# A change to a kernel

A Trainium2 kernel in raw Bass. Each change is traced through the code before it is run; then its result is given, and at the end why.

## The inputs

From the reference program:

~~~python
kernel_name = 'mk_flamingo_gated_d2_seqx_r4_4d8f2a'
~~~

The reference program's inputs, by name, type and shape:

~~~text
x: float32 [8, 256, 256]
ctx_1024: float32 [8, 256, 256]
g_xattn: float32 [2]
g_ffn: float32 [2]
L0_xattn_Wq: float32 [256, 256]
L0_xattn_bq: float32 [256]
L0_xattn_Wk: float32 [256, 256]
L0_xattn_bk: float32 [256]
L0_xattn_Wv: float32 [256, 256]
L0_xattn_bv: float32 [256]
L0_xattn_Wo: float32 [256, 256]
L0_xattn_bo: float32 [256]
L0_ffn_slot_init: float32 [64, 256]
L0_ffn_slot_scale: float32 [64, 1]
L0_ffn_w1: float32 [128, 512]
L0_ffn_b1: float32 [128]
L0_ffn_w2: float32 [64, 128]
L0_ffn_b2: float32 [64]
L0_ffn_gru_wih: float32 [768, 256]
L0_ffn_gru_whh: float32 [768, 256]
L0_ffn_gru_bih: float32 [768]
L0_ffn_gru_bhh: float32 [768]
L0_ffn_wv: float32 [256, 256]
L0_ffn_bv: float32 [256]
L0_ffn_wo: float32 [256, 256]
L0_ffn_bo: float32 [256]
L0_ffn_tau: float32 [1]
L1_xattn_gamma_media: float32 [256]
L1_xattn_beta_media: float32 [256]
L1_xattn_gamma_lat: float32 [256]
L1_xattn_beta_lat: float32 [256]
L1_xattn_Wq: float32 [256, 1024]
L1_xattn_bq: float32 [1024]
L1_xattn_Wkv: float32 [256, 2048]
L1_xattn_bkv: float32 [2048]
L1_xattn_Wo: float32 [1024, 256]
L1_xattn_bo: float32 [256]
L1_ffn_clip_x: float32 [1]
L1_ffn_clip_down: float32 [1]
L1_ffn_w_gate: float32 [704, 256]
L1_ffn_w_up: float32 [704, 256]
L1_ffn_w_down: float32 [256, 704]
~~~

## The kernel

This version passes the check below. Parts that the changes do not touch are left out, as marked.

~~~python
from contextlib import ExitStack
import numpy as np
import concourse.bass as bass
import concourse.mybir as mybir
ALU = mybir.AluOpType
ACT = mybir.ActivationFunctionType
AX_X = mybir.AxisListType.X
F32 = mybir.dt.float32
F32R = mybir.dt.float32r
BF16 = mybir.dt.bfloat16
I8 = mybir.dt.int8
P = 128
B, T, D = 8, 256, 256
NT = B * T // P
TT = T // P
DC = D // P
# ... lines 17 to 19 left out
HP = 2
# ... lines 21 to 23 left out
NS, HID = 64, 128
TOPK = 8
NPAIR = B // 2
# ... lines 27 to 31 left out
INNER = H1 * DH
KEYS = 2 * T
KT = KEYS // P
# ... lines 35 to 38 left out
CH = 512
QMAX = 127.0
def wait(eng, sem, count):
    if isinstance(count, int) and count <= 0:
        return
    eng.wait_ge(sem, count)
# ... lines 45 to 48 left out
def flat(ap):
    return ap.rearrange("p a d -> p (a d)")
def tiles(x_sb, n):
    return flat(x_sb[:, bass.ds(n * TT, TT), :])
# ... lines 53 to 59 stand in the diff
        pb = lambda name, shape, dt=F32: ctx.enter_context(nc.psum_tensor(name, shape, dt))
        sem = lambda name: sems.append(nc.alloc_semaphore(name)) or sems[-1]
        w_raw = slot["whhT"].rearrange("p (a c n) -> p a c n", a=3, c=DC)
        part = lambda t, lo, n: flat(shared[t][:, :, :])[:, lo:lo + n]
        w_hi, w_lo = (part(1, 1536 * i, 1536).rearrange("p (a c n) -> p a c n", a=3, c=DC) for i in range(2))
        wo = sb("a_wo", [P, DC, D])
        bkq = sb("a_bkq", [P, 2, DC])
        bv_col = sb("a_bv_col", [P, DC])
        bv_wide = sb("a_bv_wide", [P, DC, P])
        bo = sb("a_bo", [P, D])
        minus_half4 = sb("a_minus_half", [P, 4])
        minus_half = minus_half4[:, 0:TT]
        ctx_in = slot["ctx"].rearrange("p (t d) -> p t d", t=TT)
        stats = sb("a_stats", [P, TT, 6])
        moments = sb("a_moments", [P, TT, 2])
        var_eps = sb("a_var_eps", [P, TT])
        rstd = sb("a_rstd", [P, TT])
        xn = slot["woT"].rearrange("p (t d) -> p t d", t=TT)
# ... lines 78 to 80 left out
        k_stack = (shared[2][:, :, :, :].rearrange("p a c n -> p (a c n)").rearrange("p (r t) -> p r t", r=NR), sb("a_k_stack", [P, NR, T], F32R)[:, :, :])
        q_stack = sb("a_q_stack", [P, 2, NR, T], F32R)
        v_ones = sb("a_v_ones", [P, 2, TT, H0, VW])
        neg_max = sb("a_neg_max", [P, 2, TT, HP, 2])
        max_parts = sb("a_max_parts", [P, 2, TT, P], F32R)
        shift = part(1, 4352, 512).rearrange("p (a n) -> p a n", a=2)
        probsT = sb("a_probsT", [P, 2, HG, TT, T])
        oT = sb("a_oT", [P, 2, H0 // HG, T])
        r_sum = sb("a_r_sum", [P, TT, H0])
# ... lines 90 to 95 stand in the diff
        slot_stats = sb("a_slot_stats", [P, NT, 6])
        pS = pb("a_pS", [P, HP, TT, T])
        pT = pb("a_pT", [P, HP, TT, T])
        pO = pb("a_pO", [P, 2, T])
# ... lines 100 to 106 stand in the diff
                   dve_passed pool_passed sp_passed""".split()
        s = {k: sem("a_" + k) for k in names}
        w1, w2, wih, whh, wv_s, wo_s = (gru[k] for k in ("w1", "w2", "wih", "whh", "wv", "wo"))
        N_SMALL = 12
        SLOT_BANKS = (pK, pV)
        TURNS = [(slot["w1T"], [w1[:, c * P:(c + 1) * P] for c in range(2 * DC)])]
        for dst, src, rows in ((slot["wihT"], wih, 6), (whhT, whh, 6), (woT, wo_s, DC)):
# ... lines 114 to 120 left out
        HALF = 2 * 3 * HP * DMA
# ... lines 122 to 139 left out
        def _(sp):
            later = lambda n: not isinstance(n, int) or n > 0
            x_view = a["x"].rearrange("b (t p) d -> p (b t) d", p=P)
            def load_ctx(n):
                if later(n):
                    pause(sp, s["cT"], n, s["sp_passed"])
                sp.dma_start(ctx_in[:, :, :], a["ctx_1024"][bass.ds(n, 1), :, :].rearrange("a (t p) d -> p (a t) d", p=P)).then_inc(s["ctx"], DMA)
# ... lines 147 to 158 left out
            def load_x(n):
                pause(sp, s["stats"], n, s["sp_passed"])
                sp.dma_start(x_sb[:, bass.ds(TT * n, TT), :], a["x"][bass.ds(n, 1), :, :].rearrange("a (t p) d -> p (a t) d", p=P)).then_inc(s["x"], DMA)
# ... lines 162 to 171 left out
            sp.dma_start(x_sb[:, 0:TT, :], x_view[:, 0:TT, :]).then_inc(s["x0"], DMA)
            sp.dma_start(w_raw[:, 1, :, :], a["L0_xattn_Wk"].rearrange("(c p) n -> p c n", p=P)).then_inc(s["load_k"], DMA)
            sp.dma_start(w_raw[:, 0, :, :], a["L0_xattn_Wq"].rearrange("(c p) n -> p c n", p=P)).then_inc(s["load_q"], DMA)
            for i, name in enumerate(("L0_xattn_bk", "L0_xattn_bq")):
                for j in range(DC):
                    sp.dma_start(bkq[:, i, j:j + 1], a[name][j * P:(j + 1) * P].rearrange("(r e d) -> e d r", e=HP, d=DK), allow_slow_non_contiguous=True).then_inc(s["load_b"], DMA)
            load_ctx(1)
            sp.dma_start(x_sb[:, TT:2 * TT, :], x_view[:, TT:2 * TT, :]).then_inc(s["x1"], DMA)
            sp.dma_start(w_raw[:, 2, :, :], a["L0_xattn_Wv"].rearrange("(c p) n -> p c n", p=P)).then_inc(s["load_v"], DMA)
            sp.dma_start(bv_col[:, :], a["L0_xattn_bv"].rearrange("(c p) -> p c", p=P), allow_slow_non_contiguous=True).then_inc(s["load_v"], DMA)
            sp.dma_start(gates[:, 0:2], a["g_xattn"].partition_broadcast(P)).then_inc(s["load_g"], DMA)
            sp.dma_start(gates[:, 2:4], a["g_ffn"].partition_broadcast(P)).then_inc(s["load_g"], DMA)
            first_stacks()
            load_ctx(2)
            sp.dma_start(x_sb[:, 2 * TT:3 * TT, :], x_view[:, 2 * TT:3 * TT, :]).then_inc(s["x2"], DMA)
            stacks(1, 1, False)
            sp.dma_start(bo[:, :], a["L0_xattn_bo"].partition_broadcast(P)).then_inc(s["load_o"], DMA)
            sp.dma_start(wo[:, :, :], a["L0_xattn_Wo"].rearrange("(c p) n -> p c n", p=P)).then_inc(s["load_o"], DMA)
            for name, dst in (("L0_ffn_w1", gru["w1"]), ("L0_ffn_w2", gru["w2"])):
                sp.dma_start(dst[:, :], a[name]).then_inc(s["next"], DMA)
            for i in range(2):
# ... lines 193 to 195 left out
                sp.dma_start(wih[:, bass.ds(3 * i, 3), :], a["L0_ffn_gru_wih"].rearrange("(r p) d -> p r d", p=P)[:, bass.ds(3 * i, 3), :]).then_inc(s["next"], DMA)
# ... lines 197 to 199 left out
                sp.dma_start(whh[:, bass.ds(3 * i, 3), :], a["L0_ffn_gru_whh"].rearrange("(r p) d -> p r d", p=P)[:, bass.ds(3 * i, 3), :]).then_inc(s["next"], DMA)
# ... lines 201 to 241 left out
                nc.gpsimd.tensor_tensor(rstd[:, :], var_eps[:, :], minus_half[:, :], ALU.pow).then_inc(s["rstd"], 1)
# ... lines 243 to 279 left out
                nc.gpsimd.tensor_tensor(slot["rstd"][:, t4], slot["var_eps"][:, t4], minus_half4[:, :], ALU.pow).then_inc(s["slot_rstd"], 1)
# ... lines 281 to 285 left out
        def _(act):
# ... lines 287 to 299 left out
            def high(n, projected, parts, bank, bias, done):
# ... lines 301 to 303 left out
                if isinstance(n, int) and n == 2:
                    act.wait_ge(s["first_k"], 6 * DMA)
                    act.wait_ge(s["first_q"], 2 * DMA)
# ... lines 307 to 313 left out
            def exps(n, G, r):
                wait(act, s["PV"], G - 1)
                for e in range(HP):
                    act.wait_ge(s["ST"], 2 * n + e + 1)
                    nc.scalar.activation(probsT[:, r // 2 % 2, 2 * (r % 2) + e, :, :], pT[:, e, :, :], ACT.Exp).then_inc(s["exp"], 1)
            def shift_out(b, g):
# ... lines 320 to 322 left out
                nc.scalar.copy(shift[:, buf, :], pO[:, 1, :]).then_inc(s["shift"], 1)
# ... lines 324 to 329 left out
            def group_out(b, par, g, turned):
# ... lines 331 to 333 left out
                nc.scalar.copy(oT[:, par, g, :], pO[:, 0, :]).then_inc(s["oT"], 1)
            def onT_out(m):
                act.wait_ge(s["onT"], m + 1)
                nc.scalar.copy(oT_norm[:, :], pP[:, :]).then_inc(s["onT_sb"], 1)
            def weight_out(i):
# ... lines 339 to 343 left out
                nc.scalar.copy(dst, bank[:, 0:len(source) * P]).then_inc(s["wT_act"], 1)
# ... lines 345 to 369 left out
            act.wait_ge(s["load_k"], DMA)
            weights_hi(1, "wk")
            act.wait_ge(s["load_q"], DMA)
            nc.scalar.mul(w_raw[:, 0, :, :], w_raw[:, 0, :, :], DK ** -0.5).then_inc(s["scale"], 1)
            act.wait_ge(s["scale"], 1)
            weights_hi(0, "wq")
            act.wait_ge(s["load_b"], 4 * DMA)
            nc.scalar.mul(bkq[:, 1, :], bkq[:, 1, :], DK ** -0.5).then_inc(s["bias"], 1)
            act.wait_ge(s["bias"], 1)
# ... lines 379 to 381 left out
            act.wait_ge(s["load_v"], 2 * DMA)
            nc.scalar.copy(w_hi[:, 2, :, :], w_raw[:, 2, :, :]).then_inc(s["wv"], 1)
            q_high(0, 0, pV)
            act.wait_ge(s["ones"], 1)
            v_out(0, 0, pO[:, :, :].rearrange("p a t -> p (a t)"))
            xnT_hi(1, flat(pT[:, 1, :, :]))
            k_high(1, 1, pP)
            q_high(1, 1, pK)
            act.wait_ge(s["load_g"], 2 * DMA)
            nc.scalar.activation(gates[:, :], gates[:, :], ACT.Tanh).then_inc(s["gate"], 1)
# ... lines 392 to 395 left out
            weight_out(NTURN - 2)
            weight_out(NTURN - 1)
            for t in range(TT):
# ... lines 399 to 404 stand in the diff
                dve.wait_ge(s[done], 1)
                for c, j in COLUMNS:
                    last = nc.vector.tensor_tensor(by_place(w_lo[:, i, :, :])[:, c, j, :, :, :], by_head(w_raw[:, i, :, :])[:, c, j, :, :, :],
                                                   by_place(w_hi[:, i, :, :])[:, c, j, :, :, :].bitcast(F32), ALU.subtract)
                last.then_inc(s[done], 1)
            def norm_stats(n):
                if isinstance(n, int) and n < 3:
                    dve.wait_ge(s[("x0", "x1", "x2")[n]], DMA)
                else:
                    pause(dve, s["x"], DMA * n - 2 * DMA, s["dve_passed"])
                for t in range(TT):
                    last = nc.vector.bn_stats(stats[:, t, :], x_sb[:, bass.ds(TT * n + t, 1), :].rearrange("p a d -> p (a d)"))
                last.then_inc(s["stats"], 1)
            def norm_moments(n):
                pause(dve, s["stats"], n + 1, s["dve_passed"])
                for t in range(TT):
                    last = nc.vector.bn_aggr(moments[:, t, :], stats[:, t, :])
                last.then_inc(s["moments"], 1)
                dve.wait_ge(s["moments"], n + 1)
                wait(dve, s["rstd"], n)
                nc.vector.tensor_scalar(var_eps[:, :], moments[:, :, 1], EPS, None, ALU.add).then_inc(s["var"], 1)
            def norm_apply(n):
                dve.wait_ge(s["rstd"], n + 1)
                wait(dve, s["xT"], n)
# ... lines 429 to 431 left out
                last.then_inc(s["xn"], 1)
# ... lines 433 to 448 left out
            def pair_max(n, G, r):
                wait(dve, s["parts"], 2 * G - 2)
                for e in range(HP):
                    dve.wait_ge(s["S"], 2 * n + e + 1)
                    nc.vector.tensor_reduce(neg_max[:, r // 2 % 2, :, e, r % 2], pS[:, e, :, :], AX_X, ALU.max, negate=True).then_inc(s["max"], 1)
# ... lines 454 to 460 left out
            def out_bias(m):
                dve.wait_ge(s["wo"], m + 1)
                if isinstance(m, int) and m == 0:
                    dve.wait_ge(s["bo"], 1)
                wait(dve, s["res"], m)
                nc.vector.tensor_tensor(out_b[:, :, :], pP[:, :].rearrange("p (t d) -> p t d", d=D),
                                        bo[:, None, :].broadcast_to([P, TT, D]), ALU.add).then_inc(s["ob"], 1)
            def bias_out():
                dve.wait_ge(s["bvo"], 1)
                nc.vector.tensor_tensor(bo[:, :], pP[:, 0:D], bo[:, :], ALU.add).then_inc(s["bo"], 1)
            def residual(m):
                dve.wait_ge(s["ob"], m + 1)
                nc.vector.scalar_tensor_tensor(out=tiles(x_sb, m), in0=flat(out_b[:, :, :]), scalar=gates[:, 0:1],
                                               in1=tiles(x_sb, m), op0=ALU.mult, op1=ALU.add).then_inc(s["res"], 1)
            def weight_out(i):
                dst, source = TURNS[i]
                dve.wait_ge(s["wT"], i + 1)
                nc.vector.tensor_copy(dst, pV[:, 0:len(source) * P]).then_inc(s["wT_dve"], 1)
# ... lines 479 to 483 left out
            def slot_norm(p):
# ... lines 485 to 489 left out
                nc.vector.tensor_scalar(slot["var_eps"][:, 4 * p:4 * p + 4], slot["moments"][:, 4 * p:4 * p + 4, 1], EPS, None, ALU.add).then_inc(s["slot_var"], 1)
            def slot_apply(p):
                dve.wait_ge(s["slot_rstd"], p + 1)
                for i in range(4 * p, 4 * p + 4):
                    last = nc.vector.tensor_scalar(xn1[:, i, 0:D], x_sb[:, i, :], slot["moments"][:, i, 0:1], slot["rstd"][:, i:i + 1], ALU.subtract, ALU.mult)
                last.then_inc(s["slot_xn"], 1)
# ... lines 496 to 515 left out
                nc.vector.tensor_tensor(out_b[:, t, :], out_bank(t)[:, 0:D], bo[:, :], ALU.add).then_inc(s["ob"], 1)
# ... lines 517 to 590 left out
            nc.vector.tensor_tensor(w_lo[:, 2, :, :], w_raw[:, 2, :, :], w_hi[:, 2, :, :].bitcast(F32), ALU.subtract).then_inc(s["wv"], 1)
# ... lines 592 to 594 left out
            nc.vector.tensor_copy(bv_wide[:, :, :], bv_col[:, :, None].broadcast_to([P, DC, P])).then_inc(s["bvw"], 1)
# ... lines 596 to 610 left out
            nc.vector.scalar_tensor_tensor(out=slot["bias1"], in0=bias_bank, scalar=1.0 / NS, in1=slot["b1"],
                                           op0=ALU.mult, op1=ALU.add).then_inc(s["bias1"], 1)
# ... lines 613 to 616 left out
        def _(pe):
# ... lines 618 to 657 left out
            def scores(b, par, r):
# ... lines 659 to 665 left out
                for e in range(HP):
                    rows = slice(64 * e, 64 * e + 3 * DK)
                    wait(pe, s["max"], 2 * n - HP + e + 1)
# ... lines 669 to 672 left out
            def shifted_scores(b, par, r):
# ... lines 674 to 676 left out
                for e in range(HP):
                    rows = slice(64 * e, 64 * e + 3 * DK + 2)
                    wait(pe, s["exp"], 2 * n - HP + e + 1)
# ... lines 680 to 700 left out
            def fold_bias():
                pe.wait_ge(s["bvw"], 1)
                pe.wait_ge(s["load_o"], 2 * DMA)
                for c in range(DC):
                    last = nc.tensor.matmul(pP[:, 0:D], bv_wide[:, c, :], wo[:, c, :], start=(c == 0), stop=(c == DC - 1))
                last.then_inc(s["bvo"], 1)
            def turn_out(m, par, t):
                if t == 0 and isinstance(m, int) and m == 0:
                    pe.wait_ge(s["bo"], 1)
                if t == 0:
                    pe.wait_ge(s["oT"], 4 * m + 4)
                    wait(pe, s["ob"], m)
# ... lines 713 to 720 left out
            def out_project(m):
                pe.wait_ge(s["onT_sb"], m + 1)
                if isinstance(m, int) and m == 0:
                    pe.wait_ge(s["load_o"], 2 * DMA)
# ... lines 725 to 729 left out
            def weight_turn(i):
                dst, source = TURNS[i]
                if i == 0:
                    pe.wait_ge(s["next"], 8 * DMA)
# ... lines 734 to 744 left out
            def slot_bias():
                pe.wait_ge(s["mean"], 1)
                pe.wait_ge(s["max"], HP * NR * B)
                for c in range(DC):
                    last = nc.tensor.matmul(bias_bank, slot["w1T"][:, (DC + c) * HID:(DC + c + 1) * HID], slot["mean_s"][:, c:c + 1], start=(c == 0), stop=(c == DC - 1))
                last.then_inc(s["c1"], 1)
            def last_turn_out(t):
                if t == 0:
                    pe.wait_ge(s["oT"], 4 * B)
                    pe.wait_ge(s["max"], HP * NR * B)
# ... lines 755 to 761 left out
                last.then_inc(s["onT"], 1)
            def last_out_project(t):
                pe.wait_ge(s["onT_sb"], B + t)
                for c in range(DC):
# ... lines 766 to 771 stand in the diff
                    if r + AHEAD < NR:
                        scores(b, par, r + AHEAD)
                    if r == 0:
                        group(b - 1, 1 - par, 3)
# ... lines 776 to 826 left out
            pe.wait_ge(s["wk"], 2)
# ... lines 828 to 830 left out
            pe.wait_ge(s["wq"], 2)
            project_q(0, pV, (s["cT_lo"], 1))
            pe.wait_ge(s["wv"], 2)
# ... lines 834 to 846 left out
            pe.wait_ge(s["units"], 2 * HP * DMA)
# ... lines 848 to 852 left out
            last_turn_out(1)
            weight_turn(NTURN - 1)
            slot_bias()
            last_turn_norm(0)
# ... lines 857 to 865 stand in the diff
        pb = lambda name, shape, dt=F32: ctx.enter_context(nc.psum_tensor(name, shape, dt))
        sem = lambda name: sems.append(nc.alloc_semaphore(name)) or sems[-1]
        w1T, w2T, wihT, wvo, bvo = (slot[k] for k in ("w1T", "w2T", "wihT", "wvo", "bvo"))
        b2, bih, hs, gh_rz, gh_n, tau, bias1 = (slot[k] for k in ("b2", "bih", "hs", "gh_rz", "gh_n", "tau", "bias1"))
        whhT, woT, wv = (slot[k] for k in ("whhT", "woT", "wv"))
# ... lines 871 to 877 stand in the diff
        hT = sb("b_hT", [P, 2, 512])
        lm = sb("b_lm", [P, NT, 2, NS])
        top = sb("b_top", [P, NT, TOPK])
# ... lines 881 to 885 left out
        alpha = sb("b_alpha", [P, NPAIR, TT, 2, NS])
        wsum = sb("b_wsum", [P, NPAIR])
        r_wsum = sb("b_r_wsum", [P, NPAIR])
# ... lines 889 to 892 left out
        turned = sb("b_turned", [P, NPAIR, 512])
        rz = xT[:, :, :, :].rearrange("p a c n -> p (a c) n")
        gi = hT[:, :, :].rearrange("p a (b n) -> p (a b) n", n=D)
        cand = gi
        kvn = lm[:, 0:NT // 2, :, :].rearrange("p (t b) c n -> p t (b c n)", t=KT)
        kvf = rz
        diff = ex_top[:, :, :].rearrange("p (a b) n -> p a (b n)", a=NPAIR)
        snew = ex[:, 0:NT // 2, :, :].rearrange("p (a b) c n -> p a (b c n)", a=NPAIR)
# ... lines 901 to 907 stand in the diff
        s = {k: sem("b_" + k) for k in names}
        CHUNKS = [(lo, lo + 512) for lo in range(0, 3 * INNER, 512)]
        block = ctx.enter_context(nc.Block())
        @block.sync
        def _(sp):
            sp.dma_start(raw1[:, :, 0:INNER], a["L1_xattn_Wq"].rearrange("(c p) n -> p c n", p=P)).then_inc(s["raw"], DMA)
            sp.dma_start(raw1[:, :, INNER:2 * INNER], a["L1_xattn_Wkv"][:, 0:INNER].rearrange("(c p) n -> p c n", p=P)).then_inc(s["raw"], DMA)
            for c in range(DC):
                sp.dma_start(raw_v[c], a["L1_xattn_Wkv"][c * P:(c + 1) * P, INNER:2 * INNER]).then_inc(s["raw_v"], DMA)
            sp.dma_start(clips[:, 0:1], a["L1_ffn_clip_x"].partition_broadcast(P)).then_inc(s["load_c"], DMA)
            sp.dma_start(clips[:, 1:2], a["L1_ffn_clip_down"].partition_broadcast(P)).then_inc(s["load_c"], DMA)
            sp.dma_start(ctx_in[:, :, :], a["ctx_1024"][0, :, :].rearrange("(t p) d -> p t d", p=P)).then_inc(s["ctx"], DMA)
            column = dict(allow_slow_non_contiguous=True)
            for dst, name in ((cols["gamma"][:, 0, :], "gamma_media"), (cols["gamma"][:, 1, :], "gamma_lat"), (cols["beta"][:, 0, :], "beta_media"), (cols["beta"][:, 1, :], "beta_lat")):
                sp.dma_start(dst, a["L1_xattn_" + name].rearrange("(c p) -> p c", p=P), **column).then_inc(s["cols"], DMA)
            sp.dma_start(cols["bq"][:, :], a["L1_xattn_bq"].rearrange("(h p) -> p h", p=P), **column).then_inc(s["cols"], DMA)
            sp.dma_start(cols["bk"][:, :], a["L1_xattn_bkv"][0:INNER].rearrange("(h p) -> p h", p=P), **column).then_inc(s["cols"], DMA)
            sp.dma_start(cols["bv"][:, :], a["L1_xattn_bkv"][INNER:2 * INNER].rearrange("(h p) -> p h", p=P), **column).then_inc(s["cols"], DMA)
            sp.wait_ge(s["cols"], 7 * DMA)
# ... lines 927 to 933 stand in the diff
            t4 = slice(NT - 4, NT)
            pool.wait_ge(s["var"], 1)
            nc.gpsimd.tensor_tensor(rstd[:, t4], var_eps[:, t4], minus_half[:, :], ALU.pow).then_inc(s["rstd"], 1)
            for i in range(3):
                pool.wait_ge(s["c_var"], i + 1)
# ... lines 939 to 950 stand in the diff
            def gelu(p):
                act.wait_ge(s["h"], p + 1)
                if p >= 2:
                    act.wait_ge(s["logits"], p - 1)
                nc.scalar.activation(hT[:, p % 2, :], ps[:, 4 + p % 2, :], ACT.Gelu, bias=bias1[:, 0:1]).then_inc(s["hT"], 1)
            def exps(p):
                act.wait_ge(s["negtop"], p + 1)
                for i in range(4 * p, 4 * p + 4):
                    last = nc.scalar.activation(ex[:, i, :, :], lm[:, i, :, :], ACT.Exp, bias=neg_top[:, i:i + 1], scale=tau[:, 3:4])
                last.then_inc(s["ex"], 1)
            def high(i):
                lo, hi = CHUNKS[i]
                if i == 0:
                    act.wait_ge(s["raw"], 2 * DMA)
                if lo >= 2 * INNER:
                    if i == 4:
                        act.wait_ge(s["raw_v"], 2 * DMA)
# ... lines 968 to 970 left out
                elif hi <= INNER:
                    nc.scalar.mul(w1_hi[:, :, lo:hi], raw1[:, :, lo:hi], DH ** -0.5).then_inc(s["raw_hi"], 1)
                else:
                    nc.scalar.copy(w1_hi[:, :, lo:hi], raw1[:, :, lo:hi]).then_inc(s["raw_hi"], 1)
            def turned_out(p):
                act.wait_ge(s["turned"], p + 1)
                nc.scalar.copy(turned[:, p, :], ps[:, 4 + p, :]).then_inc(s["turned_sb"], 1)
# ... lines 978 to 983 left out
            def slots_out(p):
                act.wait_ge(s["snewT"], p + 1)
                nc.scalar.copy(snewT[:, p, :], ps[:, p, 0:D]).then_inc(s["snewT_sb"], 1)
            def values_out():
                act.wait_ge(s["wvo"], 2)
                nc.scalar.copy(wvo, ps[:, 3, :]).then_inc(s["wvo_sb"], 1)
            def val_out(p):
                act.wait_ge(s["val"], p + 1)
                nc.scalar.copy(val[:, p, :], ps[:, p, 0:D]).then_inc(s["val_sb"], 1)
            def kv_affine():
                act.wait_ge(s["kv"], 1)
                act.wait_ge(s["cols"], 7 * DMA)
                act.wait_ge(s["snew"], 2)
                for side in range(2):
                    last = nc.scalar.activation(kvf[:, 0, side * T:(side + 1) * T], ps[:, 0, side * T:(side + 1) * T], ACT.Identity,
                                                bias=cols["beta"][:, side, 0:1], scale=cols["gamma"][:, side, 0:1])
                last.then_inc(s["kvf"], 1)
# ... lines 1001 to 1007 stand in the diff
            gelu(1)
            x_out(3)
            gelu(2)
# ... lines 1011 to 1019 left out
            act.wait_ge(s["load_c"], 2 * DMA)
            nc.scalar.activation(clips[:, :], clips[:, :], ACT.Sigmoid).then_inc(s["clip"], 1)
# ... lines 1022 to 1048 left out
        def _(dve):
            def norm_last():
                for i in range(NT - 4, NT):
                    last = nc.vector.bn_stats(stats[:, i % 4, :], x_sb[:, i, :])
                last.then_inc(s["stats"], 1)
                dve.wait_ge(s["stats"], 1)
                for i in range(NT - 4, NT):
                    last = nc.vector.bn_aggr(moments[:, i, :], stats[:, i % 4, :])
                last.then_inc(s["moments"], 1)
                dve.wait_ge(s["moments"], 1)
                nc.vector.tensor_scalar(var_eps[:, NT - 4:NT], moments[:, NT - 4:NT, 1], EPS, None, ALU.add).then_inc(s["var"], 1)
            def norm_apply(p):
                dve.wait_ge(s["rstd"], 1)
                for i in range(4 * p, 4 * p + 4):
                    last = nc.vector.tensor_scalar(xn1[:, i, 0:D], x_sb[:, i, :], moments[:, i, 0:1], rstd[:, i:i + 1], ALU.subtract, ALU.mult)
                last.then_inc(s["xn"], 1)
# ... lines 1065 to 1094 left out
            def slot_means(p):
                dve.wait_ge(s["slots"], p + 1)
                nc.vector.tensor_scalar(wsum[:, p:p + 1], ps[:, p, D:D + 1], 1e-8, None, ALU.add).then_inc(s["wsum"], 1)
# ... lines 1098 to 1100 left out
                nc.vector.tensor_scalar(gi[:, p, :], ps[:, p, 0:D], r_wsum[:, p:p + 1], None, ALU.mult).then_inc(s["gi"], 1)
            def hidden_sums():
                dve.wait_ge(s["gh"], 3)
                nc.vector.tensor_tensor(gh_rz[:, :], ps[:, 3, :], gh_rz[:, :], ALU.add).then_inc(s["gh_sb"], 1)
# ... lines 1105 to 1123 left out
            def kv_affine():
# ... lines 1125 to 1129 left out
                last.then_inc(s["kvf1"], 1)
            def kv_low(c):
                dve.wait_ge(s["kv_hi"], c + 1)
                nc.vector.tensor_tensor(c_kv[:, 1, c, :], kvf[:, c, :], c_kv[:, 0, c, :].bitcast(F32), ALU.subtract).then_inc(s["kv_lo"], 1)
# ... lines 1134 to 1136 left out
            def gate_input(p):
                dve.wait_ge(s["grz"], p + 1)
                nc.vector.tensor_tensor(rz[:, p, :], ps[:, p, :], gh_rz[:, :], ALU.add).then_inc(s["rz_pre"], 1)
            def candidate(p):
# ... lines 1141 to 1144 left out
                nc.vector.tensor_tensor(cand[:, p, :], ps[:, 4 + p, 0:D], cand[:, p, :], ALU.add).then_inc(s["n3"], 1)
# ... lines 1146 to 1152 left out
            def residual(b):
                dve.wait_ge(s["out"], b + 1)
                bank = 4 + b // 2 if b % 2 == 0 else b // 2
                nc.vector.scalar_tensor_tensor(out=tiles(x_sb, b), in0=ps[:, bank, :], scalar=g_f,
                                               in1=tiles(x_sb, b), op0=ALU.mult, op1=ALU.add).then_inc(s["res"], 1)
            def low(i):
                lo, hi = CHUNKS[i]
                dve.wait_ge(s["raw_hi"], i + 1)
                nc.vector.scalar_tensor_tensor(out=w1_lo[:, :, lo:hi], in0=raw1[:, :, lo:hi], scalar=DH ** -0.5 if hi <= INNER else 1.0,
                                               in1=w1_hi[:, :, lo:hi].bitcast(F32), op0=ALU.mult, op1=ALU.subtract).then_inc(s["raw_lo"], 1)
# ... lines 1163 to 1209 left out
            dve.wait_ge(s["cols"], 7 * DMA)
            nc.vector.tensor_scalar(cols["bq"][:, :], cols["bq"][:, :], DH ** -0.5, None, ALU.mult).then_inc(s["bq"], 1)
# ... lines 1212 to 1214 left out
            residual(7)
            kv_low(1)
        @block.tensor
        def _(pe):
# ... lines 1219 to 1236 stand in the diff
                if p >= 2:
                    pe.wait_ge(s["lg"], p - 1)
                for i in range(4):
                    last = nc.tensor.matmul(ps[:, 6 + p % 2, i * NS:(i + 1) * NS], hT[:, p % 2, i * P:(i + 1) * P], w2T[:, :],
                                            start=True, stop=True)
                last.then_inc(s["logits"], 1)
            def gather(p):
# ... lines 1244 to 1250 stand in the diff
                                                start=(t == 0), stop=(t == TT - 1))
                last.then_inc(s["slots"], 1)
            def turn_alpha(p):
                if p == 0:
                    pe.wait_ge(s["hT"], NPAIR)
                if p == 2:
                    pe.wait_ge(s["lg"], NPAIR)
                for t in range(TT):
                    last = nc.tensor.transpose(ps[:, 4 + p, (DC + t) * P:(DC + t + 1) * P], alpha[:, p, t, :, :].rearrange("p a s -> p (a s)"), ident[:, :])
                last.then_inc(s["turned_a"], 1)
            def turn_gi(p):
                pe.wait_ge(s["gi"], p + 1)
                for c in range(DC):
                    last = nc.tensor.transpose(ps[:, 4 + p, c * P:(c + 1) * P], gi[:, p, c * P:(c + 1) * P], ident[:, :])
# ... lines 1265 to 1295 left out
            def hidden_gates(bank, lo, hi):
                for c in range(DC):
                    last = nc.tensor.matmul(ps[:, bank, 0:hi - lo], hsT[:, c * P:(c + 1) * P], whhT[:, c * G3 + lo:c * G3 + hi], start=(c == 0), stop=(c == DC - 1))
                last.then_inc(s["gh"], 1)
            def value_bias():
                for k in range(DC):
                    last = nc.tensor.matmul(ps[:, 7, D:2 * D], bv_rows[:, k, :], woT[:, k * D:(k + 1) * D], start=(k == 0), stop=(k == DC - 1))
                last.then_inc(s["gh"], 1)
            def fold_values(d):
                if d == 0:
                    pe.wait_ge(s["gi"], NPAIR)
                for k in range(DC):
                    last = nc.tensor.matmul(ps[:, 3, d * D:(d + 1) * D], wv[:, k, d * P:(d + 1) * P], woT[:, k * D:(k + 1) * D], start=(k == 0), stop=(k == DC - 1))
                last.then_inc(s["wvo"], 1)
            def turn_kv(c):
                if c == 0:
                    pe.wait_ge(s["ctxn"], 1)
                    pe.wait_ge(s["latn"], 1)
                    pe.wait_ge(s["res"], 2)
# ... lines 1315 to 1322 stand in the diff
            logits(0)
            turn_x(3)
            hidden(2)
            logits(1)
# ... lines 1327 to 1333 stand in the diff
            gather(1)
            turn_alpha(1)
            turn_gi(0)
            gather(2)
# ... lines 1338 to 1373 left out
def attention1(nc, a, x_sb, ident, g_x, w_hi, w_lo, c_kv, cols, ctx_in, xT3, amax, ident_b, ones_row, ffn_w, ffn_scales, ffn_w8, wT, xscale, clips, down, wo_raw, raw_v):
    ctx, sems = ExitStack(), []
    with ctx:
        sb = lambda name, shape, dt=F32: ctx.enter_context(nc.sbuf_tensor(name, shape, dt))
        pb = lambda name, shape, dt=F32: ctx.enter_context(nc.psum_tensor(name, shape, dt))
        sem = lambda name: sems.append(nc.alloc_semaphore(name)) or sems[-1]
        wo_hi = sb("c_wo_hi", [P, H1, D], F32R)
        warm = sb("c_warm", [P, 1])
        WO_AT = (0, 3, 5, 9)
        wo_lo = sb("c_wo_lo", [P, H1, D], F32R)
        bo = sb("c_bo", [P, D])
        minus_half = sb("c_minus_half", [P, KT])
        stats = sb("c_stats", [P, KT, 6])
        moments = sb("c_moments", [P, KT, 2])
        var_eps = sb("c_var_eps", [P, KT])
        rstd = sb("c_rstd", [P, KT])
# ... lines 1390 to 1415 left out
        ob = sb("c_ob", [P, TT, D])
# ... lines 1417 to 1425 left out
        pS = pb("c_pS", [P, 2, KEYS])
        pT = pb("c_pT", [P, 2, KEYS])
        pO = pb("c_pO", [P, 512])
        pX = pb("c_pX", [P, TT, D])
        pK = pb("c_pK", [P, 512])
# ... lines 1431 to 1487 left out
        def _(act):
            def kv_affine(n, c, bank=pQ):
                act.wait_ge(s["kv"], DC * (n - 1) + c + 1)
                wait(act, s["kv_lo"], DC * (n - 1) + c)
                for side in range(2):
                    last = nc.scalar.activation(kvf[:, side * T:(side + 1) * T], bank[:, side * T:(side + 1) * T], ACT.Identity,
                                                bias=beta[:, side, c:c + 1], scale=gamma[:, side, c:c + 1])
# ... lines 1495 to 1627 left out
                nc.vector.tensor_scalar(ve[:, :], mo[:, :, 1], EPS, None, ALU.add).then_inc(s["var" + tag], 1)
# ... lines 1629 to 1726 left out
                nc.vector.tensor_tensor(ob[:, :, :], pX[:, :, :], bo[:, None, :].broadcast_to([P, TT, D]), ALU.add).then_inc(s["ob"], 1)
# ... lines 1728 to 2103 left out
def ffn1(nc, a, x_sb, ident, ident_b, ones_row, g_f, scales, wT, dT, dscale, xT3, xscale, clips, out):
    ctx, sems = ExitStack(), []
    with ctx:
        sb = lambda name, shape, dt=F32: ctx.enter_context(nc.sbuf_tensor(name, shape, dt))
        pb = lambda name, shape, dt=F32: ctx.enter_context(nc.psum_tensor(name, shape, dt))
# ... lines 2109 to 2120 left out
        xT = sb("e_xT", [P, 2, DC, CH], BF16)
# ... lines 2122 to 2171 left out
                nc.gpsimd.tensor_copy(xT[:, k % 2, :, :], x8[:, k % 2, :, :]).then_inc(s["xT"], 1)
# ... lines 2173 to 2235 left out
        def _(dve):
# ... lines 2237 to 2239 left out
            nc.vector.tensor_copy(xT[:, 0, :, :], x8[:, 0, :, :]).then_inc(s["xT_first"], 1)
# ... lines 2241 to 2289 left out
            nc.vector.tensor_scalar(fscale[:, :], pY[:, 1, 0:D], xscale[:, 2:3], g_f, ALU.mult, ALU.mult).then_inc(s["fscale"], 1)
# ... lines 2291 to 2301 left out
            def finish(b):
# ... lines 2303 to 2311 left out
                nc.vector.tensor_tensor(x_sb[:, TT * b:TT * (b + 1), :], scaled[:, b % 2, :, :], x_sb[:, TT * b:TT * (b + 1), :], ALU.add).then_inc(s["res"], 1)
# ... lines 2313 to 2319 left out
        def _(pe):
            for n in range(NTILE):
                k, i = divmod(n, FT)
                r = rows_of(i)
                if i == 0:
                    pe.wait_ge(s[("xT_first", "xT")[k > 0]], max(k, 1))
# ... lines 2326 to 2328 left out
                last.then_inc(s["gate"], 1)
# ... lines 2330 to 2357 left out
def program(nc, a, out):
    with ExitStack() as ctx:
        sb = lambda name, shape, dt=F32: ctx.enter_context(nc.sbuf_tensor(name, shape, dt))
        x_sb = sb("x_sb", [P, NT, D])
        ident = sb("ident", [P, P])
        gates = sb("gates", [P, 4])
        gru = {
            "w1": sb("w1", [P, 2 * D]), "w2": sb("w2", [NS, HID]), "wih": sb("wih", [P, 6, D]), "whh": sb("whh", [P, 6, D]),
            "wv": sb("wv0", [P, DC, D]), "wo": sb("wo0", [P, DC, D]),
        }
        xn = sb("xn", [P, NT, D + 1])
        amax = sb("amax", [P, B + 1])
        xscale = sb("xscale", [P, 4])
        ctx_in = sb("ctx_in", [P, TT, D])
        clips = sb("clips", [P, 2])
        c_cols = {k: sb("c_" + k, [P] + n) for k, n in (("gamma", [2, DC]), ("beta", [2, DC]), ("bq", [H1]), ("bk", [H1]), ("bv", [H1]))}
        dscale = sb("ffn_dscale", [P, DC])
        ffn_scales = [sb(name, [P, 2, FT]) for name in ("ffn_wmax", "ffn_wscale", "ffn_winv")]
        ffn_w8 = [gru[name][:, :, :].rearrange("p c n -> p (c n)").bitcast(I8)[:, 0:FT * D].rearrange("p (t d) -> p t d", d=D) for name in ("wv", "wo")]
        raw = {k: gru[k][:, :, :].rearrange("p c n -> p (c n)") for k in ("whh", "wv", "wo")}
        wT = raw["whh"].bitcast(BF16)[:, 0:2 * DC * FF].rearrange("p (k c f) -> p k c f", k=2, c=DC)
        d8 = raw["wv"].bitcast(I8)[:, 0:DC * FF].rearrange("p (c f) -> p c f", c=DC)
        db = (gru["w1"][:, :].bitcast(BF16)[:, 0:FF], raw["wo"].bitcast(BF16)[:, 0:FF])
# ... lines 2381 to 2386 stand in the diff
            c_kv = split_w.enter_context(nc.sbuf_tensor("c_kv0", [P, 2, DC, KEYS], F32R))
# ... lines 2388 to 2395 stand in the diff
            dT = wd_raw[:, :, :].rearrange("p c n -> p (c n)").bitcast(BF16)[:, 0:FT * D].rearrange("p (i d) -> p i d", d=D)
            attention1(nc, a, x_sb, ident, gates[:, 1:2], w1_hi, w1_lo, c_kv, c_cols, ctx_in, xT3, amax, ident_b, ones_row, (gru["wih"][:, :, :], gru["whh"][:, :, :]), ffn_scales, ffn_w8, wT, xscale, clips, (wd_raw, d8, db, dscale, dT), wo_raw, raw_v)
            ffn1(nc, a, x_sb, ident, ident_b, ones_row, gates[:, 3:4], ffn_scales, wT, dT, dscale, xT3, xscale, clips, out)
_INS = [
# ... lines 2400 to 2424 left out
~~~

## The check

Each version is built for the chip and then run in the instruction-level simulator with its race detector on. The run must end, and the outputs must be finite and agree with the reference within bounds. A version can fail by a data race, a semaphore race, a deadlock, NaN or inf, wrong values, a read of memory that it has not written, or a refusal by the build. The simulator fills memory that was never written with NaN and refuses most reads of bytes that still belong to an earlier tile.

## Change 1, to the kernel above

~~~diff
--- before.py
+++ after.py
@@ -53,7 +53,7 @@
 def in_turn(batch):
     for b in range(B):
         batch(b, b % 2, b == 0, b == B - 1)
-def attention0(nc, a, x_sb, ident, gates, gru, slot, xn1, shared):
+def attention0(nc, a, x_sb, ident, gates, gru, slot, xn1, shared, xT_first):
     ctx, sems = ExitStack(), []
     with ctx:
         sb = lambda name, shape, dt=F32: ctx.enter_context(nc.sbuf_tensor(name, shape, dt))
@@ -90,6 +90,7 @@
         o_norm = sb("a_o_norm", [P, TT, D])
         oT_norm = sb("a_oT_norm", [P, DC * T])
         out_b = sb("a_out_b", [P, TT, D])
+        warm = sb("a_warm", [P, 1])
         unit = out_b[0:2, 0, :]
         whhT, woT = slot["whhT"], slot["woT"]
         hsT, bv_rows = slot["ctx"][:, 0:DC * P], slot["ctx"][:, DC * P:2 * DC * P].rearrange("p (c n) -> p c n", c=DC)
@@ -100,7 +101,7 @@
         pP = pb("a_pP", [P, 512])
         pK = pb("a_pK", [P, 512])
         pV = pb("a_pV", [P, 512])
-        names = """bvw bvo bo bias x0 x1 x2 x ident ident0 first_k first_q gate load_k load_q load_v load_b load_g load_o ctx next wk wq wv scale
+        names = """warm slot_xT slot_xT_sb bvw bvo bo bias x0 x1 x2 x ident ident0 first_k first_q gate load_k load_q load_v load_b load_g load_o ctx next wk wq wv scale
                    const ones zeros unit units stats moments var rstd xn cT cT_hi cT_lo xT xT_hi xT_lo k k_hi k_lo q q_hi
                    q_lo stack0 stack1 v vb S max parts turned shift shifted0 shifted1 ST exp PV oT oQ rsum on onT onT_sb wo ob res
                    small wT wT_act wT_dve hs tau mean c1 bias1 bvx gh_pre slot_stats slot_moments slot_var slot_rstd slot_xn
@@ -399,6 +400,11 @@
                 act.wait_ge(s["onT"], B + t)
                 nc.scalar.copy(oT_norm[:, :].rearrange("p (c t) -> p c t", c=DC)[:, :, t * P:(t + 1) * P],
                                onT_bank(t).rearrange("p (c t) -> p c t", c=DC)).then_inc(s["onT_sb"], 1)
+            nc.scalar.activation(warm[:, :], minus_half4[:, 0:1], ACT.Gelu).then_inc(s["warm"], 1)
+            act.wait_ge(s["slot_xT"], 1)
+            for c in range(DC):
+                last = nc.scalar.copy(xT_first[c], flat(pS[:, c, :, :]))
+            last.then_inc(s["slot_xT_sb"], 1)
         @block.vector
         def _(dve):
             def weights_lo(i, done):
@@ -766,6 +772,14 @@
                     last = nc.tensor.matmul(out_bank(t)[:, 0:D], oT_norm[:, c * T + t * P:c * T + (t + 1) * P], wo[:, c, :],
                                             start=(c == 0), stop=(c == DC - 1))
                 last.then_inc(s["wo"], 1)
+            def slot_turn(p):
+                pe.wait_ge(s["slot_xn"], p + 1)
+                pe.wait_ge(s["ob"], B + p)
+                pe.wait_ge(s["bias1"], 1)
+                for c in range(DC):
+                    for i in range(4):
+                        last = nc.tensor.transpose(flat((pS, pT)[p][:, c, :, :])[:, i * P:(i + 1) * P], xn1[:, 4 * p + i, c * P:(c + 1) * P], ident[:, :])
+                last.then_inc(s["slot_xT"], 1)
             def last_batch(b, par):
                 for r in range(NR):
                     shifted_scores(b, par, r)
@@ -857,9 +871,11 @@
             last_turn_norm(1)
             last_out_project(0)
             last_out_project(1)
+            slot_turn(0)
+            slot_turn(1)
     nc.clear_and_free_semaphores(sems)
     nc.all_engine_barrier()
-def slots0(nc, a, x_sb, ident, g_f, slot, xn1, w1_hi, w1_lo, ctx_in, clips, c_kv, cols, raw_v):
+def slots0(nc, a, x_sb, ident, g_f, slot, xn1, w1_hi, w1_lo, ctx_in, clips, c_kv, cols, raw_v, xT_first):
     ctx, sems = ExitStack(), []
     with ctx:
         sb = lambda name, shape, dt=F32: ctx.enter_context(nc.sbuf_tensor(name, shape, dt))
@@ -871,7 +887,6 @@
         hsT, bv_rows = slot["ctx"][:, 0:DC * P], slot["ctx"][:, DC * P:2 * DC * P].rearrange("p (c n) -> p c n", c=DC)
         moments, var_eps, rstd = (slot[k] for k in ("moments", "var_eps", "rstd"))
         raw1 = sb("b_raw1", [P, DC, 2 * INNER])
-        warm = sb("b_warm", [P, 2])
         minus_half = sb("b_minus_half", [P, 4])
         stats = sb("b_stats", [P, 4, 6])
         xT = sb("b_xT", [P, 2, DC, 512])
@@ -901,7 +916,7 @@
         snewT = ex[:, NT // 2:NT, :, :].rearrange("p (a b) c n -> p a (b c n)", a=NPAIR)
         val = lm[:, NT // 2:NT, :, :].rearrange("p (a b) c n -> p a (b c n)", a=NPAIR)
         ps = pb("b_ps", [P, 8, 512])
-        names = """raw raw_v kvf1 ctx load_c clip warm0 warm ones const stats moments var rstd
+        names = """raw raw_v kvf1 ctx load_c clip ones const stats moments var rstd
                    xn xT xT_sb h hT lg logits top lm negtop ex extop sumtop rtop alpha slots wsum rwsum gi
                    turned_a turned turned_sb grz gn rz_pre rz n1 n3 cand diff zd snew snewT snewT_sb val val_sb out
                    res raw_hi raw_lo cols gh gh_sb wvo wvo_sb c_stats c_moments c_var c_rstd ctxn lat latn bq kv kvf kv_hi kv_lo""".split()
@@ -927,7 +942,6 @@
             sp.wait_ge(s["ctx"], DMA)
         @block.gpsimd
         def _(pool):
-            nc.gpsimd.memset(warm[:, :], 0.0).then_inc(s["warm0"], 1)
             nc.gpsimd.memset(minus_half[:, :], -0.5).then_inc(s["const"], 1)
             nc.gpsimd.memset(xn1[:, :, D:D + 1], 1.0).then_inc(s["ones"], 1)
             pool.wait_ge(s["const"], 1)
@@ -939,12 +953,11 @@
                 nc.gpsimd.tensor_tensor(c_rstd[:, i, :], c_var[:, i, :], minus_half[:, 0:TT], ALU.pow).then_inc(s["c_rstd"], 1)
         @block.scalar
         def _(act):
-            act.wait_ge(s["warm0"], 1)
-            nc.scalar.activation(warm[:, 0:1], warm[:, 1:2], ACT.Gelu).then_inc(s["warm"], 1)
             def x_out(p):
-                act.wait_ge(s["xT"], p + 1)
                 if p >= 2:
-                    act.wait_ge(s["h"], p - 1)
+                    act.wait_ge(s["xT"], p - 1)
+                if p == 3:
+                    act.wait_ge(s["h"], 2)
                 for c in range(DC):
                     last = nc.scalar.copy(xT[:, p % 2, c, :], ps[:, 2 * (p % 2) + c, :])
                 last.then_inc(s["xT_sb"], 1)
@@ -1001,7 +1014,6 @@
             def kv_high(c):
                 act.wait_ge(s[("kvf", "kvf1")[c]], 1)
                 nc.scalar.copy(c_kv[:, 0, c, :], kvf[:, c, :]).then_inc(s["kv_hi"], 1)
-            x_out(0)
             x_out(1)
             gelu(0)
             x_out(2)
@@ -1219,18 +1231,18 @@
             def turn_x(p):
                 if p == NPAIR - 1:
                     pe.wait_ge(s["xn"], 1)
-                if p >= 2:
-                    pe.wait_ge(s["xT_sb"], p - 1)
+                if p == 3:
+                    pe.wait_ge(s["xT_sb"], 1)
                 for c in range(DC):
                     for i in range(4):
                         last = nc.tensor.transpose(ps[:, 2 * (p % 2) + c, i * P:(i + 1) * P], xn1[:, 4 * p + i, c * P:(c + 1) * P], ident[:, :])
                 last.then_inc(s["xT"], 1)
             def hidden(p):
-                pe.wait_ge(s["xT_sb"], p + 1)
+                wait(pe, s["xT_sb"], p)
                 if p >= 2:
                     pe.wait_ge(s["hT"], p - 1)
                 for c in range(DC):
-                    last = nc.tensor.matmul(ps[:, 4 + p % 2, :], w1T[:, c * HID:(c + 1) * HID], xT[:, p % 2, c, :], start=(c == 0), stop=(c == DC - 1))
+                    last = nc.tensor.matmul(ps[:, 4 + p % 2, :], w1T[:, c * HID:(c + 1) * HID], xT[:, p % 2, c, :] if p else xT_first[c], start=(c == 0), stop=(c == DC - 1))
                 last.then_inc(s["h"], 1)
             def logits(p):
                 pe.wait_ge(s["hT"], p + 1)
@@ -1244,7 +1256,7 @@
                 pe.wait_ge(s["alpha"], p + 1)
                 if p == 0:
                     pe.wait_ge(s["ones"], 1)
-                    pe.wait_ge(s["xT_sb"], NPAIR)
+                    pe.wait_ge(s["xT_sb"], NPAIR - 1)
                 for par in range(2):
                     for t in range(TT):
                         last = nc.tensor.matmul(ps[NS * par:NS * (par + 1), p, 0:D + 1], alpha[:, p, t, par, :], xn1[:, 4 * p + 2 * par + t, :],
@@ -1315,8 +1327,6 @@
                 for t in range(KT):
                     last = nc.tensor.transpose(ps[:, 4 * c, t * P:(t + 1) * P], kvn[:, t, c * P:(c + 1) * P], ident[:, :])
                 last.then_inc(s["kv"], 1)
-            turn_x(0)
-            turn_x(1)
             hidden(0)
             turn_x(2)
             hidden(1)
@@ -1327,7 +1337,7 @@
             hidden(3)
             logits(2)
             logits(3)
-            pe.wait_ge(s["xT_sb"], NPAIR)
+            pe.wait_ge(s["xT_sb"], NPAIR - 1)
             hidden_gates(3, 0, 2 * D)
             gather(0)
             turn_alpha(0)
@@ -2381,6 +2391,7 @@
         wo_raw = xn[:, :, :].rearrange("p n d -> p (n d)")[:, 0:H1 * D].rearrange("p (h d) -> p h d", d=D)
         xT3 = xn[:, :, :].rearrange("p n d -> p (n d)")[:, 0:DC * B * T].rearrange("p (c t) -> p c t", c=DC)
         raw_v = [gru[name][:, :, :].rearrange("p c n -> p (c n)")[:, 0:INNER] for name in ("wih", "whh")]
+        xT_first = [gru[name][:, :, :].rearrange("p c n -> p (c n)")[:, INNER:INNER + 512] for name in ("wih", "whh")]
         with ExitStack() as split_w:
             w1_hi = split_w.enter_context(nc.sbuf_tensor("w1_hi", [P, DC, 3 * INNER], F32R))
             w1_lo = split_w.enter_context(nc.sbuf_tensor("w1_lo", [P, DC, 3 * INNER], F32R))
@@ -2388,8 +2399,8 @@
             with ExitStack() as slot_w:
                 slot = {k: slot_w.enter_context(nc.sbuf_tensor("s_" + k, [P] + n, F32)) for k, n in SLOT_TILES}
                 slot = {k: v[:, :] if len(v.shape) == 2 else v[:, :, :] for k, v in slot.items()}
-                attention0(nc, a, x_sb, ident, gates, {k: v[:] for k, v in gru.items()}, slot, xn, (w1_hi, w1_lo, c_kv))
-                slots0(nc, a, x_sb, ident, gates[:, 2:3], {**slot, "wv": gru["wv"][:]}, xn, w1_hi, w1_lo, ctx_in, clips, c_kv, c_cols, raw_v)
+                attention0(nc, a, x_sb, ident, gates, {k: v[:] for k, v in gru.items()}, slot, xn, (w1_hi, w1_lo, c_kv), xT_first)
+                slots0(nc, a, x_sb, ident, gates[:, 2:3], {**slot, "wv": gru["wv"][:]}, xn, w1_hi, w1_lo, ctx_in, clips, c_kv, c_cols, raw_v, xT_first)
             ident_b = split_w.enter_context(nc.sbuf_tensor("ident_b", [P, P], BF16))
             ones_row = split_w.enter_context(nc.sbuf_tensor("ones_row", [P, P], F32))
             wd_raw = split_w.enter_context(nc.sbuf_tensor("wd_raw", [P, DC, FF], F32))
~~~

### Trace

1. The hunks, in order.
 - `attention0` takes `xT_first`. It gains `warm` ([P, 1], 4 bytes per partition) and the semaphores `warm`, `slot_xT`, `slot_xT_sb`.
 - ACT's tail gains a Gelu into `warm`, a wait on `slot_xT` ≥ 1, and two copies from `pS` to `xT_first`.
 - PE gains `slot_turn(0)` into `pS` and `slot_turn(1)` into `pT`, after `last_out_project(1)`.
 - `slots0` loses `b_warm`, its memset, its Gelu and the semaphores `warm0` and `warm`.
 - `x_out`, `turn_x`, `hidden` and two `xT_sb` waits are renumbered. `x_out(0)`, `turn_x(0)` and `turn_x(1)` go.
 - `program` makes `xT_first` from columns `INNER:INNER + 512` of `wih` and `whh`.

2. Columns of `xT_first`. `high` takes `lo >= 2 * INNER` to begin at chunk `i == 4`, and chunks are 512 wide, so 2·INNER = 2048 and INNER = 1024. `wih` and `whh` are `[P, 6, D]`, or 1536 columns flat. The slice 1024:1536 fits exactly. `raw_v` uses 0:1024, so the early DMA of `slots0` into `raw_v` misses it.

3. Does the ACT copy overwrite rows 4 and 5 of `wih` and `whh` while PE still turns them? The last `weight_turn(NTURN - 1)` is issued on PE before `slot_turn(0)`. ACT waits for the increment on `slot_turn(0)`'s last transpose. The Trainium skill's TensorE page states that matmuls start and complete in program order, so the turns have finished. The loads finished earlier, behind `s["next"]` at `8 * DMA`. This order holds.

4. `slot_turn` operands. `pS` is [P, 2, 2, 256] fp32: 4096 bytes, two banks, and `pS[:, c, :, :]` is bank c. `flat` gives [P, 512], and i = 0..3 write 128 columns each. The input is `xn1[:, 4p + i, c*128:(c+1)*128]`, 128×128 fp32, against `ident`. The operands are legal: SBUF inputs, PSUM output, fp32.

5. Can the waits be met? `out_bias` makes one `ob` increment per m; batches 0..6 give 7. The last batch adds one per t, making 8 and 9. `slot_turn(0)` asks for 8 and `slot_turn(1)` for 9. `slot_xn` must reach 1 and 2; `slots0` normalises only tiles NT-4..NT-1, leaving pairs 0..2 to `slot_apply`. `bias1` follows `slot_bias`, issued earlier on PE. DVE has no printed wait on `slot_xT`, so no cycle appears. The call order in DVE's left-out lines is not visible.

6. Are earlier readers of `pS` and `pT` done? `last_turn_out` already waits for all `max` increments, so `pair_max` has left `pS`. For `pT`, `ob` ≥ 8 follows `wo`, `onT_sb`, `onT` and the final `oT` groups, which follow the exponentials. The readers of `out_bank(t)` are covered by `ob`, and the reader of `bias_bank` by `bias1`. The definitions of the bank helpers are left out, but each printed reader signals one of these semaphores.

7. ACT tail. `warm` reads `minus_half4[:, 0:1]`. GpSimd reads that same column for `rstd`; DVE applies `rstd`, PE turns the result and ACT consumes it many batches earlier. The memset is thereby ordered through waits. The input is −0.5, Gelu of it is finite, and nothing reads `warm`. The two copies wait for `slot_xT` 1, which only PE raises. While they read banks 0 and 1, `slot_turn(1)` writes `pT`, banks 2 and 3: no bank is shared.

8. The handover into `slots0`. Allocation order gives `pS` banks 0–1, `pT` 2–3, `pO` 4, `pP` 5, `pK` 6, `pV` 7. `b_ps` covers all eight, so `ps[:, 2 + c, :]` is `pT[:, c]`. `x_out(1)` reads `ps[:, 2, :]` and `ps[:, 3, :]` without an `xT` wait, and without a write under the name `b_ps`.

9. Is that read ordered? Between the stages stand the block's end, the semaphore clear and `nc.all_engine_barrier()`. The unchanged code crosses the same boundary with data: `turn_x(0)` read `xn1` written by DVE's `slot_apply` with no wait in `slots0`. The same boundary orders PE's transposes and ACT's `xT_first` copies, which `hidden(0)` reads without a wait.

10. Could the read be refused as another tensor's bytes? The bytes are physically written, banks 2 and 3 entirely, and no write touches them between. Only the name differs, `a_pT` against `b_ps`. Whether the simulator assigns PSUM bytes to a raw tensor's name or only to addresses is not settled by printed lines. This remains the chief risk; by address the data is the right one.

11. Counts in `slots0`. `xT` becomes 1 after `turn_x(2)` and 2 after `turn_x(3)`; `x_out(2)` waits for 1 and `x_out(3)` for 2. `xT_sb` becomes 1, 2, 3 after `x_out(1)`, `(2)`, `(3)`. `hidden(p)` waits for p: 0, 1, 2, 3. `turn_x(3)` rewrites banks 2–3 after `xT_sb` ≥ 1, when `x_out(1)` has read them. `turn_x(2)` rewrites banks 0–1, whose reader finished before the barrier.

12. Reuse of `xT`. `x_out(2)` writes half 0, which `hidden(0)` no longer reads, so dropping its `h` wait is sound. `x_out(3)` writes half 1 after `h` ≥ 2, which is `hidden(1)` done. PE order is `hidden(0)`, `turn_x(2)`, `hidden(1)`, `logits(0)`, `turn_x(3)`; ACT order is `x_out(1)`, `gelu(0)`, `x_out(2)`, `gelu(1)`, `x_out(3)`. Walking both gives progress at every wait.

13. Later reuse of banks. `hidden_gates(3, …)` and `gather(0)` now wait for `NPAIR - 1` = 3, the final `xT_sb`, so all `x_out` reads precede the writes. The removed `warm0` wait guarded only the removed Gelu. `minus_half` keeps its `const` wait.

14. Weighing. Counts, banks and columns agree, and no race or deadlock appears. The riskiest access is `x_out(1)` reading `ps[:, 2:4]` from `pT`'s transposes; `nc.all_engine_barrier()` orders it and the bank layout makes the address match. The forecast is a pass, with a refusal of the cross-name PSUM read as the main alternative.

Verdict before the run: it passes the check (chance of passing: 64 in 100).

### Result

The version read memory that it had not written, or went out of bounds.

~~~text
RuntimeError: Attempt to read data for psum tensor b_ps (id: 7) accessed memory that's potentially conflicting with
  - a_pT (line 60, 
~~~

## Trying a fix

Step 10 names this fault: `x_out(1)` reads through `b_ps` (id 7) what `slot_turn(1)` wrote as `a_pT`; line 60 is the `pb` helper, and the message is cut there. One PSUM tensor must span both stages; `xT_first` already keeps its name.

~~~diff
--- before.py
+++ after.py
@@ -54,5 +54,5 @@
     for b in range(B):
         batch(b, b % 2, b == 0, b == B - 1)
-def attention0(nc, a, x_sb, ident, gates, gru, slot, xn1, shared, xT_first):
+def attention0(nc, a, x_sb, ident, gates, gru, slot, xn1, shared, xT_first, ps):
     ctx, sems = ExitStack(), []
     with ctx:
@@ -96,10 +96,10 @@
         hsT, bv_rows = slot["ctx"][:, 0:DC * P], slot["ctx"][:, DC * P:2 * DC * P].rearrange("p (c n) -> p c n", c=DC)
         slot_stats = sb("a_slot_stats", [P, NT, 6])
-        pS = pb("a_pS", [P, HP, TT, T])
-        pT = pb("a_pT", [P, HP, TT, T])
-        pO = pb("a_pO", [P, 2, T])
-        pP = pb("a_pP", [P, 512])
-        pK = pb("a_pK", [P, 512])
-        pV = pb("a_pV", [P, 512])
+        pS = ps[:, 0:2, :].rearrange("p e (t n) -> p e t n", t=TT)
+        pT = ps[:, 2:4, :].rearrange("p e (t n) -> p e t n", t=TT)
+        pO = ps[:, 4, :].rearrange("p (a t) -> p a t", a=2)
+        pP = ps[:, 5, :]
+        pK = ps[:, 6, :]
+        pV = ps[:, 7, :]
         names = """warm slot_xT slot_xT_sb bvw bvo bo bias x0 x1 x2 x ident ident0 first_k first_q gate load_k load_q load_v load_b load_g load_o ctx next wk wq wv scale
                    const ones zeros unit units stats moments var rstd xn cT cT_hi cT_lo xT xT_hi xT_lo k k_hi k_lo q q_hi
@@ -876,5 +876,5 @@
     nc.clear_and_free_semaphores(sems)
     nc.all_engine_barrier()
-def slots0(nc, a, x_sb, ident, g_f, slot, xn1, w1_hi, w1_lo, ctx_in, clips, c_kv, cols, raw_v, xT_first):
+def slots0(nc, a, x_sb, ident, g_f, slot, xn1, w1_hi, w1_lo, ctx_in, clips, c_kv, cols, raw_v, xT_first, ps):
     ctx, sems = ExitStack(), []
     with ctx:
@@ -916,5 +916,4 @@
         snewT = ex[:, NT // 2:NT, :, :].rearrange("p (a b) c n -> p a (b c n)", a=NPAIR)
         val = lm[:, NT // 2:NT, :, :].rearrange("p (a b) c n -> p a (b c n)", a=NPAIR)
-        ps = pb("b_ps", [P, 8, 512])
         names = """raw raw_v kvf1 ctx load_c clip ones const stats moments var rstd
                    xn xT xT_sb h hT lg logits top lm negtop ex extop sumtop rtop alpha slots wsum rwsum gi
@@ -2400,6 +2399,7 @@
                 slot = {k: slot_w.enter_context(nc.sbuf_tensor("s_" + k, [P] + n, F32)) for k, n in SLOT_TILES}
                 slot = {k: v[:, :] if len(v.shape) == 2 else v[:, :, :] for k, v in slot.items()}
-                attention0(nc, a, x_sb, ident, gates, {k: v[:] for k, v in gru.items()}, slot, xn, (w1_hi, w1_lo, c_kv), xT_first)
-                slots0(nc, a, x_sb, ident, gates[:, 2:3], {**slot, "wv": gru["wv"][:]}, xn, w1_hi, w1_lo, ctx_in, clips, c_kv, c_cols, raw_v, xT_first)
+                slot_ps = slot_w.enter_context(nc.psum_tensor("slot_ps", [P, 8, 512], F32))
+                attention0(nc, a, x_sb, ident, gates, {k: v[:] for k, v in gru.items()}, slot, xn, (w1_hi, w1_lo, c_kv), xT_first, slot_ps)
+                slots0(nc, a, x_sb, ident, gates[:, 2:3], {**slot, "wv": gru["wv"][:]}, xn, w1_hi, w1_lo, ctx_in, clips, c_kv, c_cols, raw_v, xT_first, slot_ps)
             ident_b = split_w.enter_context(nc.sbuf_tensor("ident_b", [P, P], BF16))
             ones_row = split_w.enter_context(nc.sbuf_tensor("ones_row", [P, P], F32))
~~~

`slot_turn(1)` writes and `x_out(1)` reads banks 2 and 3 of the one tensor `slot_ps`, so no name changes hands. Its eight banks equal the old total of 2 + 2 + 1 + 1 + 1 + 1, and `slot_w` frees them before `attention1`. The bank views keep their shapes. The risks are a left-out line that needs a tensor rather than a view, and a later fault that the refusal hid; both seem smaller than the chance of a pass. Chance of passing: 80 in 100.

The patched version passed the check.

The pass confirms that one tensor across both stages ends the refusal. If the old tensors lay in allocation order, the instructions and banks are as before, so the patch only quiets the ownership check; the patched version was not run on a chip. It adds no wait and gives up no part of the change. The left-out lines accept the views, which the forecast for the patch could not check.

## Why change 1 failed

The deciding rule is the check's own: the simulator refuses most reads of bytes that still belong to an earlier tile, and the run shows that this covers raw PSUM tensors of two stages.

Before the change, `turn_x(1)` wrote banks 2 and 3 through the `ps` of `slots0`, and `x_out(1)` waited for `xT` before it read them. The change deleted that write along with the wait.

Only the checker objects to the name: with the tensors in allocation order the banks coincide.

The trace in hindsight. Step 10 asked the right question, "Only the name differs, `a_pT` against `b_ps`", but called the rule "not settled by printed lines". The check's text bears on it: most reads of bytes that still belong to an earlier tile are refused. Step 14 then let "the bank layout makes the address match" outweigh that rule.

Step 9 leaned on a weak precedent. Its example, `xn1`, is a single SBUF tensor passed to both stages, and `xT_first` is likewise a view of shared `gru` tensors. Neither shows that data may cross under a new PSUM tensor. Step 8 had already noted that the read came "without a write under the name `b_ps`"; setting the two `pb` allocations beside the deleted `turn_x(1)` would have finished the case.

The counts in steps 11 and 12 hold on recount, and the patched version passed with them unchanged.

To carry over. When a change carries data in on-chip memory, such as PSUM here, from one stage to the next, check that the writer and the readers use the same allocated tensor. Matching addresses and a barrier do not satisfy a checker that tracks which tensor owns the bytes.
